# A change to a kernel

A Trainium2 kernel in Tile. Each change is traced through the code before it is run; then its result is given, and at the end why.

## The inputs

From the reference program:

~~~python
kernel_name = 'mk_adj_ffn_d1_adj_256_a23c91'
def setup_inputs(seed: int = 0):
    np.random.seed(seed)
    _w = jnp.asarray
    def _rec_inputs():
        import jax
        import jax.numpy as jnp
        _gk = jax.random.key(seed)
        x = -0.000929 + 1 * jax.random.normal(jax.random.fold_in(_gk, 1), (4096, 256), jnp.float32)
        _w = (1.0 + jnp.arange(4096, dtype=jnp.float32)) ** -0.5
        _w = _w / _w.mean()
        _pij = jnp.clip(0.0078125 * _w[:, None] * _w[None, :], 0.0, 1.0)
        _a = jax.random.uniform(jax.random.fold_in(_gk, 2), (4096, 4096)) < _pij
        adj = _a.astype(jnp.int32)
        return x, adj
    x, adj = _rec_inputs()
    def _L0_gnn_setup():
        import jax, jax.numpy as jnp
        import numpy as np
        N, IN_DIM, OUT_DIM, HEADS = (4096, 256, 256, 4)
        HEAD_DIM = OUT_DIM // HEADS
        NEG_INF = -9000000000000000.0
        LN_EPS = 1e-05
        key = jax.random.key(seed)
        ks = jax.random.split(key, 8)
        x = jax.random.normal(ks[0], (N, IN_DIM), dtype=jnp.float32)
        adj = jax.random.randint(ks[1], (N, N), 0, 2, dtype=jnp.int32)
        W = jax.random.normal(ks[2], (HEADS, IN_DIM, HEAD_DIM), dtype=jnp.float32) * (1.0 / np.sqrt(IN_DIM))
        a1 = jax.random.normal(ks[3], (HEADS, HEAD_DIM), dtype=jnp.float32) * (1.0 / np.sqrt(2 * HEAD_DIM))
        a2 = jax.random.normal(ks[4], (HEADS, HEAD_DIM), dtype=jnp.float32) * (1.0 / np.sqrt(2 * HEAD_DIM))
        Wr = jax.random.normal(ks[5], (IN_DIM, OUT_DIM), dtype=jnp.float32) * (1.0 / np.sqrt(IN_DIM))
        br = jax.random.normal(ks[6], (OUT_DIM,), dtype=jnp.float32) * 0.01
        gamma = jnp.ones((OUT_DIM,), dtype=jnp.float32)
        beta = jnp.zeros((OUT_DIM,), dtype=jnp.float32)
        return {'x': x, 'adj': adj, 'W': W, 'a1': a1, 'a2': a2, 'Wr': Wr, 'br': br, 'gamma': gamma, 'beta': beta}
    _L0_gnn_all = _L0_gnn_setup()
    _L0_gnn_in = {k: v for k, v in _L0_gnn_all.items() if k in ('W', 'a1', 'a2', 'Wr', 'br', 'gamma', 'beta', )}
    del _L0_gnn_all
    def _L0_ffn_setup():
        import jax, jax.numpy as jnp
        import numpy as np
        TOP_K = 2
        key = jax.random.key(seed)
        ks = jax.random.split(key, 4)
        B, L, D, H, E = (8, 4096, 256, 1024, 8)
        s = 0.02
        return {'x': jax.random.normal(ks[0], (B, L, D), jnp.float32), 'Wg': jax.random.normal(ks[1], (D, E), jnp.float32) * s, 'bg': jnp.zeros((E,), jnp.float32), 'W1': jax.random.normal(ks[2], (E, D, H), jnp.float32) * s, 'b1': jnp.zeros((E, H), jnp.float32), 'W2': jax.random.normal(ks[3], (E, H, D), jnp.float32) * s, 'b2': jnp.zeros((E, D), jnp.float32)}
    _L0_ffn_all = _L0_ffn_setup()
    _L0_ffn_in = {k: v for k, v in _L0_ffn_all.items() if k in ('Wg', 'bg', 'W1', 'b1', 'W2', 'b2', )}
    del _L0_ffn_all
    return {
        "x": x,
        "adj": adj,
        "L0_gnn_W": _L0_gnn_in["W"],
        "L0_gnn_a1": _L0_gnn_in["a1"],
        "L0_gnn_a2": _L0_gnn_in["a2"],
        "L0_gnn_Wr": _L0_gnn_in["Wr"],
        "L0_gnn_br": _L0_gnn_in["br"],
        "L0_gnn_gamma": _L0_gnn_in["gamma"],
        "L0_gnn_beta": _L0_gnn_in["beta"],
        "L0_ffn_Wg": _L0_ffn_in["Wg"],
        "L0_ffn_bg": _L0_ffn_in["bg"],
        "L0_ffn_W1": _L0_ffn_in["W1"],
        "L0_ffn_b1": _L0_ffn_in["b1"],
        "L0_ffn_W2": _L0_ffn_in["W2"],
        "L0_ffn_b2": _L0_ffn_in["b2"],
    }
~~~

## The kernel

This version passes the check below. Parts that the changes do not touch are left out, as marked.

~~~python
from contextlib import ExitStack
from functools import partial
import concourse.bass as bass
import concourse.tile as tile
from concourse import bass_isa, mybir
from concourse._compat import with_exitstack
from concourse.bass import ts
from concourse.masks import make_identity
F32 = mybir.dt.float32
I32 = mybir.dt.int32
BF16 = mybir.dt.bfloat16
AF = mybir.ActivationFunctionType
OP = mybir.AluOpType
AX = mybir.AxisListType
PSUM = bass.MemoryType.PSUM
P = 128
EPS = 1e-5
SLOPE = 0.2
SPREAD = 40.0
BIG = 1e30
TINY = 1e-27
# ... lines 22 to 28 stand in the diff
    return bass.AP(tensor=vec.tensor, offset=vec.offset, ap=[[0, P], [1, n]])
@with_exitstack
def gat_then_moe(
    ctx: ExitStack,
    tc: tile.TileContext,
    x: bass.AP,
    adjT: bass.AP,
    W: bass.AP,
    a1: bass.AP,
    a2: bass.AP,
    Wr: bass.AP,
    br: bass.AP,
    gamma: bass.AP,
    beta: bass.AP,
    Wg: bass.AP,
    bg: bass.AP,
    W1: bass.AP,
    b1: bass.AP,
    W2: bass.AP,
    b2: bass.AP,
    out: bass.AP,
):
    nc = tc.nc
    N, D = x.shape
    H, _, K = W.shape
    E, _, F = W1.shape
    NT = N // P
    DC = D // P
    FC = F // P
    B = 512
    NB = N // B
    HB = 2
    R = HB * B
# ... lines 62 to 66 left out
    KT = -(-N // TT)
    LAG = 6
    W_1, W_2, ID, FIRST, RW = D, D + 1, D + 2, D + 3, D + 4
    TB = B // P
    HK = H * K
    Q = 32
    const = ctx.enter_context(tc.tile_pool(name="const", bufs=1))
    small = ctx.enter_context(tc.tile_pool(name="small", bufs=3))
    ident = const.tile([P, P], F32)
    make_identity(nc, ident)
    made = nc.cur_bb.bb.instructions[-1]
    lists = nc.dram_tensor("lists", [E * LIST, RW], F32, kind="Internal").ap()
    parts = nc.dram_tensor("parts", [NB, H, B], F32, kind="Internal").ap()
    residual = nc.dram_tensor("residual", [N, D], F32, kind="Internal").ap()
# ... lines 81 to 96 left out
    before = const.tile([P, P], BF16)
    all1 = const.tile([P, P], BF16)
    nc.vector.memset(all1, 1.0)
    steps = numbers("steps", [P, KT], [[TT, KT]])
# ... lines 101 to 104 left out
    def made_of_numbers():
        nc.vector.tensor_scalar(before, ahead, 0.0, None, op0=OP.is_gt)
        nc.vector.tensor_copy(token16, token[:, :2])
    others = const.tile([CH, E], F32)
    def rows_of(mat, b):
        return mat[ts(b, B), :].rearrange("(t p) d -> p t d", p=P)
    def rstd_of(var, n, part=1.0):
        v = small.tile([P, n], F32, tag="v", name="v")
        nc.vector.tensor_scalar(v, var, part, EPS, op0=OP.mult, op1=OP.add)
        s = small.tile([P, n], F32, tag="s", name="s")
        nc.scalar.activation(s, v, AF.Sqrt)
        r = small.tile([P, n], F32, tag="r", name="r")
        nc.vector.reciprocal(r, s)
        q = small.tile([P, n], F32, tag="q", name="q")
        nc.vector.tensor_tensor(q, r, r, OP.mult)
# ... lines 120 to 137 stand in the diff
        for t in range(TB):
            st = small.tile([P, 6], F32, tag="st", name="st")
            nc.vector.bn_stats(st, src[:, t, :])
            nc.vector.bn_aggr(mv[:, t, :], st)
        return mv
    def sums_of(name, n=TB):
        return small.tile([P, n], F32, tag=name, name=name)
    def squares(square, src, off, junk):
        for t in range(TB):
            nc.scalar.activation(
                junk[:, t, :], src[:, t, :], AF.Square, bias=off[:, t : t + 1],
                accum_out=square[:, t : t + 1],
            )
    def means(total):
        off = sums_of("off", HB * TB)
        nc.vector.tensor_scalar(off, total, -1.0 / D, None, op0=OP.mult)
        return off
    moe = ctx.enter_context(tc.tile_pool(name="moe", bufs=1))
    fin = ctx.enter_context(tc.tile_pool(name="fin", bufs=1))
    ps = ctx.enter_context(tc.tile_pool(name="ps", bufs=1, space=PSUM))
# ... lines 158 to 161 left out
    def large(name):
        return home[0].tile([P, TB, D], F32, tag="large", name=name, bufs=3)
    def first_large(name):
        return fin.tile([P, TB, D], F32, tag="first", name=name, bufs=2)
    def loaded(name):
        return fin.tile([P, TB, D], F32, tag="loaded", name=name, bufs=2)
    def residuals(name):
        return fin.tile([P, TB, D], F32, tag="residual", name=name, bufs=1)
    def bank(shape, name):
        return ps.tile(shape, F32, tag="bank", name=name, bufs=3)
# ... lines 172 to 191 left out
            "rows": moe_tile(f"rows{tag}", [P, width]),
# ... lines 193 to 209 left out
    def plan(t, width, n, tiles, used):
        wide = [P, width, E]
# ... lines 212 to 236 left out
            nc.vector.tensor_reduce(t["rows"], past, AX.X, OP.add)
            nc.vector.tensor_tensor(place, place, t["rows"], OP.add)
        nc.vector.tensor_scalar(place, place, float(TT), None, op0=OP.mult)
        nc.vector.tensor_tensor(past, own, n.unsqueeze(1).to_broadcast(wide), OP.mult)
        nc.vector.tensor_reduce(t["rows"], past, AX.X, OP.add)
        nc.vector.tensor_tensor(t["rows"], t["rows"], place, OP.subtract)
# ... lines 243 to 359 left out
    ordered, strict = [False], [False]
    def order_of(ins):
        if ordered[0] or strict[0]:
            queue(ins)
        return ins.ins
# ... lines 365 to 370 left out
    def load_rows_of(t, i, xr):
        rows = t["parts"] * CH
        first = entry(t, 1, i, E * LIST - WT)
        ins = nc.sync.dma_start(
            xr, lists[bass.ds(first, rows), :].rearrange("(c p) d -> p c d", p=CH)
        ).ins
        for i in listed:
            after(ins, i, "rows of the tile")
    def load_blocks_of(t, i, xb, known):
        first = entry(t, 1, i, E * LIST - WT)
        rows = lists[bass.ds(first, t["parts"] * CH), :]
        begun = [nc.sync.dma_start(known, rows[:, D:].rearrange("(c p) d -> p c d", p=CH))]
        for c in range(DC):
            for a in range(P // Q):
                here = c * P + a * Q
                begun.append(nc.sync.dma_start(
                    xb[ts(a, Q), c], rows[:, here : here + Q].rearrange("(k p) d -> p k d", p=Q)
                ))
        for ins in begun:
            for i in listed:
                after(ins.ins, i, "rows of the tile")
    def load_first(t, i, w1):
        e = entry(t, 0, i, E - 1)
        nc.sync.dma_start(w1, W1[bass.ds(e, 1)].rearrange("o (c p) f -> p (o c) f", p=P))
    def turn_rows_of(xr, xT):
        for c in range(DC):
            pt = bank([P, TT], "pt")
            for k in range(TT // CH):
                order_of(nc.tensor.transpose(pt[:, ts(k, CH)], xr[:, k, ts(c, P)], ident))
            if c % 2 == 0 or strict[0] or (ordered[0] and given_out):
                nc.scalar.copy(xT[:, c, :], pt)
            else:
                nc.vector.tensor_copy(xT[:, c, :], pt)
    given_out = []
    with ExitStack() as layer:
        gat = layer.enter_context(tc.tile_pool(name="gat", bufs=1))
# ... lines 407 to 423 stand in the diff
            nc.gpsimd.dma_start(gam, over_partitions(gamma, D))
            nc.gpsimd.dma_start(bet, over_partitions(beta, D))
            nc.gpsimd.dma_start(b1r, b1.rearrange("e (c p) -> (e c) p", p=P))
        all1f = gat.tile([P, P], F32)
        nc.vector.memset(all1f, 1.0)
# ... lines 429 to 457 stand in the diff
        first_masks = first_masks.rearrange("p (t r) -> p t r", t=TB)
        first_adj = er1[:, 1].rearrange("p h r -> p (h r)").bitcast(I32)
        first_adj = first_adj.rearrange("p (t r) -> p t r", t=2)
        ha = gat.tile([P, NT, HK], F32)
        unit = gat.tile([P, NT, H, HB + 1], F32)
        nc.gpsimd.memset(unit, 0.0)
        sums = gat.tile([P, DC, NB], F32)
        eb = gat.tile([P, NT, H], F32)
        acc = [
            [
                ps.tile([P, B], F32, tag=f"acc{half}{i}", name=f"acc{half}{i}")
                for i in range(H // 2)
            ]
            for half in range(HB)
        ]
        den = ps.tile([P, B], F32, tag="den")
        nc.vector.memset(den, 0.0)
        turned = {}
# ... lines 476 to 484 stand in the diff
                for t in range(TB):
                    nc.sync.dma_start(xb[:, t, :], x[ts(t, P), :])
            else:
                nc.sync.dma_start(xb, rows_of(x, b))
            return xb
        def measured(b, xb=None):
            if xb is None:
                xb = rows_loaded(b)
# ... lines 493 to 501 stand in the diff
            nc.scalar.activation(
                xb[:, t, :], xb[:, t, :], AF.Identity, bias=off[:, t : t + 1],
                scale=r[:, t : t + 1],
            )
        def turn_row(pt, xb, t):
            for c in range(DC):
                ins = order_of(nc.tensor.transpose(
                    pt[c][:, ts(t, P)], xb[:, t, ts(c, P)], ident
                ))
            return ins
# ... lines 512 to 534 stand in the diff
            yield
            for t in range(TB):
                normal_row(found, t)
            yield
            pt = banks_turned()
            for t in range(TB):
                turn_row(pt, found[0], t)
# ... lines 542 to 554 stand in the diff
                nc.vector.memset(unit[:, here, :, 1], 1.0)
            for t0 in range(0, TB, 2):
                pair = range(t0, t0 + 2)
                phs = [bank([P, HK + 2 * H], "ph") for t in pair]
                for t in pair:
# ... lines 560 to 572 stand in the diff
                    ph = phs[t - t0]
                    mine = ha[:, b * TB + t, :].rearrange("p (h k) -> p h k", h=H)
                    h4 = ph[:, :HK].rearrange("p (h k) -> p h k", h=H)
                    if apart:
                        nc.vector.tensor_tensor(sc[:, t, :], ph[:, HK:], limits, OP.add)
                        ed = unit[:, b * TB + t, :, 1]
                        nc.scalar.activation(ed, sc[:, t, :H], AF.Exp, scale=SLOPE)
                        nc.vector.tensor_tensor(
                            mine, h4, ed.unsqueeze(2).to_broadcast([P, H, K]), OP.mult
                        )
# ... lines 583 to 594 stand in the diff
                nc.scalar.activation(eb[:, here, :], cols, AF.Exp, scale=1.0 - SLOPE)
                nc.vector.tensor_scalar(turn, rows, 0.0, None, op0=OP.max)
                nc.scalar.activation(part, part, AF.Exp, scale=SLOPE - 1.0)
            else:
                nc.vector.tensor_copy(eb[:, here, :], cols)
# ... lines 600 to 649 stand in the diff
            sp = small.tile([H * TB, P], F32, tag="sp", name="sp")
            nc.scalar.copy(sp, pp)
            queue_of.dma_start(
                parts[b].rearrange("h (t p) -> h t p", p=P),
                sp,
            )
        def load_rows(er, b, n, queue_of):
            queue_of.dma_start(
                er.rearrange("p s h r -> p (s h r)"), over_partitions(parts[b], n * H * B)
            )
        def mean_of_h():
            xm = small.tile([P, DC], F32, tag="xm", name="xm", bufs=1)
            nc.vector.tensor_reduce(xm, sums, AX.X, OP.add)
            nc.vector.tensor_scalar(xm, xm, 1.0 / N, None, op0=OP.mult)
            pm = bank([P, H // 2], "pm")
            for i in range(H // 2):
                for c in range(DC):
                    order_of(nc.tensor.matmul(
                        pm[:, i : i + 1], wall[:, c, ts(i, P)], xm[:, c : c + 1],
                        start=(c == 0), stop=(c == DC - 1),
                    ))
            nc.vector.tensor_scalar(hbar, pm, TINY, None, op0=OP.mult)
        def load_adj(pool, rows, j, n, bufs):
            at = pool.tile([P, n, len(rows)], I32, tag="adj", name="adj", bufs=bufs)
            nc.sync.dma_start(
                at,
                adjT[j * P : (j + n) * P, rows.start : rows.stop].rearrange(
                    "(t p) i -> p t i", p=P
                ),
            )
            return at
        def rows_of_head(w, j, half, h):
            for g in range(K // Q):
# ... lines 683 to 694 left out
        def attend(w, j, halves, sums_first=None):
# ... lines 696 to 709 left out
            if sums_first is None:
                sums_first = j in (0, NT - 1)
# ... lines 712 to 718 left out
        def route_rows(b, xe):
            n = xe.shape[1]
            turned_rows = []
            for g in range(0, n, TB):
                xT = large("xT").rearrange("p t d -> p (t d)")
                turned_rows.append(xT.rearrange("p (c i) -> p c i", c=DC))
                for c in range(DC):
                    pt = bank([P, B], "ptx")
# ... lines 727 to 733 left out
            for xT in turned_rows:
                pl = bank([P, P], "pl")
# ... lines 736 to 741 left out
                lTs.append(small.tile([P, P], F32, tag="lT", name="lT", bufs=2))
# ... lines 743 to 767 left out
                f = small.tile([P, n], F32, tag="first", name="first")
# ... lines 769 to 816 left out
            if b == 0:
# ... lines 818 to 829 left out
                po = bank([CH, E], "po")
                hit = home[0].tile([P, 2, E, CH], BF16, tag="large", name="hit", bufs=3)
# ... lines 832 to 845 left out
            for t in range(n):
                for k in range(2):
                    ins = nc.gpsimd.indirect_dma_start(
# ... lines 849 to 854 left out
        def finish_blocks(a):
# ... lines 856 to 894 left out
            off = means(total)
# ... lines 896 to 921 left out
            off = means(total)
# ... lines 923 to 935 left out
        def normal(into, src, off, r):
            for t in range(TB):
                nc.scalar.activation(
                    into[:, t, :], src[:, t, :], AF.Identity,
                    bias=off[:, t : t + 1], scale=r[:, t : t + 1],
                )
        def results_of(y, u, z):
# ... lines 943 to 948 left out
            for t in range(TB):
                for h in range(H):
                    nc.scalar.activation(
                        y[:, t, ts(h, K)], pts[t // 2][:, t % 2, ts(h, K)], AF.Copy,
                        scale=z[:, t, h : h + 1],
                    )
        def loads_of(b, room):
            xb, rb = loaded("xf"), room("rb")
# ... lines 957 to 979 left out
        def last_block(b, u, z, given, xe):
            xb, rb = given
            y = large("y")
            for t in range(0, TB, 2):
                pt = bank([P, 2, HK], "ptr")
# ... lines 985 to 998 left out
            ins = nc.vector.tensor_tensor(y, y, rb, OP.add).ins
# ... lines 1000 to 1003 left out
            mv = moments(y)
# ... lines 1005 to 1008 left out
            r, _ = root_of(mv[:, :, 1], TB)
            for t in range(TB):
                nc.vector.scalar_tensor_tensor(
                    y[:, t, :], y[:, t, :], r[:, t : t + 1], xb[:, t, :],
                    op0=OP.mult, op1=OP.add,
                )
            nc.gpsimd.dma_start(rows_of(out, b), y)
            mv = moments(y)
            r, _ = root_of(mv[:, :, 1], TB)
            for t in range(TB):
                nc.vector.tensor_scalar(
                    xe[:, t, :D], y[:, t, :], mv[:, t, 0:1], r[:, t : t + 1],
                    op0=OP.subtract, op1=OP.mult,
                )
            for _ in range(4):
                yield
            yield from route_rows(b, xe)
        def first_tile():
            plan_early()
            load_rows_of(early, 0, xr0)
            load_first(early, 0, w10)
        def turn_first():
            turn_rows_of(xr0, xT0)
        def gelu_next(known):
            nc.scalar.activation(warm, known, AF.Gelu)
        def fresh():
            last[0] = None
            listed.clear()
        def load_mask(a, j):
            at = load_adj(gat, range(a * R, (a + 1) * R), j, 1, 3)
            am = gat.tile([P, R], BF16, tag="am", name="am", bufs=3)
            mask_of(at[:, 0], am)
# ... lines 1041 to 1087 stand in the diff
                    mine = range(b * B, (b + 1) * B)
                    rows, top = er0[:, 0], er0[:, 1]
                    load_rows(er0[:, :1], b, 1, nc.scalar)
                    nc.vector.memset(top, -BIG)
                    for j in range(NT):
                        if j % 2 == 0:
                            at = load_adj(work, mine, j, 2, 2)
                        off = work.tile([P, B], F32, tag="off", name="off", bufs=1)
                        nc.vector.tensor_scalar(
                            off, at[:, j % 2, :], 0.0, -BIG, op0=OP.is_le, op1=OP.mult
                        )
                        for h in range(H):
                            nc.vector.scalar_tensor_tensor(
                                top[:, h, :], off, eb[:, j, h : h + 1], top[:, h, :],
# ... lines 1102 to 1105 left out
                    nc.vector.tensor_tensor(mx, mx, rows, OP.add)
                    nc.vector.scalar_tensor_tensor(
                        mx, mx, SLOPE, mx, op0=OP.mult, op1=OP.max
                    )
                    for j in range(NT):
                        if j % 2 == 0:
                            at = load_adj(work, mine, j, 2, 2)
                        off = work.tile([P, B], F32, tag="off", name="off", bufs=1)
                        nc.vector.tensor_scalar(
                            off, at[:, j % 2, :], 0.0, -BIG, op0=OP.is_le, op1=OP.mult
                        )
                        w = work.tile(full, F32, tag="w", name="w", bufs=2)
                        for h in range(H):
                            nc.vector.tensor_scalar(
                                w[:, h, :], rows[:, h, :], eb[:, j, h : h + 1], None,
                                op0=OP.add,
                            )
                        nc.vector.scalar_tensor_tensor(
                            w, w, SLOPE, w, op0=OP.mult, op1=OP.max
                        )
                        nc.vector.tensor_tensor(w, w, mx, OP.subtract)
                        nc.vector.tensor_tensor(
                            w, w, off.unsqueeze(1).to_broadcast(full), OP.add
                        )
                        nc.scalar.activation(w, w, AF.Exp)
                        attend({b % HB: [w[:, h, :] for h in range(H)]}, j, [b % HB])
                    if b % HB == HB - 1 and b + 1 < NB:
                        for _ in finish_blocks(b // HB):
# ... lines 1134 to 1140 left out
        if next(ways) == 1:
            with tc.tile_pool(name="sep", bufs=2) as work:
                def weigh(er, am, j, halves):
                    these = slice(halves[0], halves[-1] + 1)
                    mask = am.rearrange("p (s r) -> p s r", s=HB)
                    w = [[] for half in range(HB)]
                    for h in range(H):
                        wh = work.tile([P, HB, B], F32, tag="w", name="w", bufs=10)
                        nc.vector.scalar_tensor_tensor(
                            wh[:, these], er[:, these, h], eb[:, j, h : h + 1], mask[:, these],
                            op0=OP.max, op1=OP.min,
                        )
                        for half in range(HB):
                            w[half].append(wh[:, half])
                    return w
                both = list(range(HB))
                ers = [er0, er1]
                er = er0
                pending = None
# ... lines 1160 to 1186 stand in the diff
                for a in range(NR):
                    later = None
                    for j in range(0 if a else TB, NT):
                        attend(
                            weigh(er, load_mask(a, j), j, both), j, both,
                            False if (a, j) == (NR - 1, NT - 1) else None,
                        )
                        if a == 0:
                            prepare_at(TB + j)
                        if pending:
                            next(pending, None)
                        if a == 1 and j == 1:
                            turn_biases()
                        if a + 1 == NR and j == 3:
                            first_tile()
                        if a + 1 == NR and j == 29:
                            turn_first()
                            gelu_next(xT0[:, DC - 1, :1])
                        if j == 20 and a + 1 < NR:
                            later = ers[(a + 1) % 2]
                            load_rows(later, (a + 1) * HB, HB, nc.scalar)
                    if a == 0:
                        mean_of_h()
                    er = later
                    if a + 1 < NR:
                        pending = finish_blocks(a)
                        next(pending)
                strict[0] = False
        for _ in ways:
            pass
    work = ctx.enter_context(tc.tile_pool(name="ffn", bufs=2))
# ... lines 1218 to 1241 left out
    def prepare(job):
# ... lines 1243 to 1248 left out
        bias = work.tile([P, FC], F32, tag="bias", name="bias", bufs=3)
# ... lines 1250 to 1271 left out
        job.update(bias=bias, ids=ids, share=share)
    def turn(job):
# ... lines 1274 to 1281 left out
        xT = work.tile([P, DC, nch * CH], F32, tag="xT", name="xT")
# ... lines 1283 to 1290 left out
    def up(job, xT):
        nch = job["nch"]
        hT = work.tile([P, FC, nch * CH], F32, tag="hT", name="hT")
        for f in range(FC):
            tag = ("acc00", "acc10", "acc01")[turns[0] % 3]
            ph = ps.tile([P, nch * CH], F32, tag=tag, name="ph")
# ... lines 1297 to 1308 left out
    def down(job, hT):
        w2, ids, share, nch, b2b = (job[k] for k in ("w2", "ids", "share", "nch", "b2b"))
        b2s = []
        for k in range(nch):
            bufs, mine = (2, "_last") if job["last"] else (4, "")
            b2s.append(work.tile([CH, D], F32, tag="b2s" + mine, name="b2s", bufs=bufs))
            with tc.issue_after(job["gelu"]):
                nc.scalar.activation(b2s[k], b2b, AF.Identity, scale=share[:, k : k + 1])
        for k in range(nch):
            if optional[0]:
                po = bank([CH, D], "po")
            else:
                po = ps.tile([CH, D], F32, tag=("acc11", "den")[rounds[0] % 2], name="po")
# ... lines 1322 to 1347 left out
    ordered[0] = True
# ... lines 1349 to 1381 left out
    xT = turn(job)
    for i in range(len(todo)):
# ... lines 1384 to 1390 left out
        if nxt:
            xT = turn(nxt)
# ... lines 1393 to 1421 left out
def kernel(**inputs):
# ... lines 1423 to 1427 left out
    for name in _INS:
# ... lines 1429 to 1431 left out
        args.append(
            nc.dram_tensor(f"in_{name}", a.shape, mybir.dt.from_np(a.dtype), kind="ExternalInput").ap()
        )
    args.append(nc.dram_tensor("out_0", inputs["x"].shape, F32, kind="ExternalOutput").ap())
# ... lines 1436 to 1439 left out
~~~

## The check

Each version is built for the chip and then run in the instruction-level simulator with its race detector on. The run must end, and the outputs must be finite and agree with the reference within bounds. A version can fail by a data race, a semaphore race, a deadlock, NaN or inf, wrong values, a read of memory that it has not written, or a refusal by the build. The simulator fills memory that was never written with NaN and refuses most reads of bytes that still belong to an earlier tile. Tile gives a tile its slot at its first write; tiles of one tag take their slots in the order in which the code first writes them, while other ready work may be reordered; a deadlock over slots is found when the kernel is built. The race detector takes semaphore waits and drains, with what follows from them, as order. Queue order serves between TensorE's matmuls and transposes, except in the row-tile case below; on another engine it does not order a compute instruction's write after an earlier compute instruction's read, whatever the distance. It also counts as data races, when nothing orders them, two engines on one PSUM bank and 32-partition quadrant, reads included; two matmuls from different row tiles of one tiling mode into one bank and quadrant; and two Pool instructions in which different Q7 cores both read or both write the same 16 partitions, the cores being counted from each operand's start partition. A wait on an engine's compute instruction covers its earlier compute instructions. Most reads of SBUF or PSUM bytes last written under another tensor's name are refused, padding included.

## Change 1, to the kernel above

~~~diff
--- before.py
+++ after.py
@@ -22,7 +22,6 @@
 CH = P
 TT = 2 * CH
 WT = 3 * CH
-WARM = 37
 LIST = 36 * CH
 PLACE = (2, 3, 0, 1)
 def over_partitions(vec, n):
@@ -120,18 +119,20 @@
         nc.vector.scalar_tensor_tensor(q, q, -0.5, v, op0=OP.mult, op1=OP.mult)
         nc.vector.scalar_tensor_tensor(r, q, 1.5, r, op0=OP.add, op1=OP.mult)
         return r
-    def root_of(var, n, part=1.0, steps=3):
+    def root_of(var, n, part=1.0, steps=3, sign=1, r=None):
         v = small.tile([P, n], F32, tag="v", name="v")
         nc.vector.tensor_scalar(v, var, part, EPS, op0=OP.mult, op1=OP.add)
-        r = small.tile([P, n], F32, tag="r", name="r")
+        if r is None:
+            r = small.tile([P, n], F32, tag="r", name="r")
         nc.vector.tensor_scalar(
             r.bitcast(I32), v.bitcast(I32), -0.5, 1597463007.0, op0=OP.mult, op1=OP.add
         )
         q = small.tile([P, n], F32, tag="q", name="q")
-        for _ in range(steps):
+        for i in range(steps):
+            way = sign if i + 1 == steps else 1
             nc.vector.tensor_tensor(q, r, r, OP.mult)
-            nc.vector.scalar_tensor_tensor(q, q, -0.5, v, op0=OP.mult, op1=OP.mult)
-            nc.vector.scalar_tensor_tensor(r, q, 1.5, r, op0=OP.add, op1=OP.mult)
+            nc.vector.scalar_tensor_tensor(q, q, -0.5 * way, v, op0=OP.mult, op1=OP.mult)
+            nc.vector.scalar_tensor_tensor(r, q, 1.5 * way, r, op0=OP.add, op1=OP.mult)
         return r, v
     def moments(src):
         mv = small.tile([P, TB, 2], F32, tag="mv", name="mv")
@@ -407,17 +408,26 @@
         wall = gat.tile([P, DC, HK + 2 * H], F32)
         wr = gat.tile([P, DC, D], F32)
         brm = gat.tile([P, D], F32)
-        ab = large("ab").rearrange("p t d -> p (t d)")[:, : 2 * HK]
-        ab = ab.rearrange("p (s k) -> p s k", s=2)
-        nc.scalar.dma_start(ab[:, 0], over_partitions(a1, HK))
-        nc.scalar.dma_start(ab[:, 1], over_partitions(a2, HK))
         for c in range(DC):
             nc.scalar.dma_start(
                 wall[:, c, :HK].rearrange("p (h k) -> p h k", h=H),
                 W[:, ts(c, P), :].rearrange("h p k -> p h k"),
             )
-        nc.scalar.dma_start(wr, Wr.rearrange("(c p) d -> p c d", p=P))
-        nc.scalar.dma_start(brm, over_partitions(br, D))
+        columns = gat.tile([P, 2, 2], F32)
+        for side, vec in enumerate((a1, a2)):
+            nc.scalar.dma_start(
+                columns[:, :, side],
+                bass.AP(tensor=vec.tensor, offset=vec.offset, ap=[[1, P], [P, 2]]),
+            )
+        heads = gat.tile([P, 2, 2, H], F32)
+        nc.gpsimd.memset(heads, 0.0)
+        for i in range(2):
+            for q in range(2):
+                nc.gpsimd.tensor_copy(
+                    heads[ts(q, K), i, :, 2 * i + q], columns[ts(q, K), i, :]
+                )
+        nc.gpsimd.dma_start(wr, Wr.rearrange("(c p) d -> p c d", p=P))
+        nc.gpsimd.dma_start(brm, over_partitions(br, D))
         def rest_of_loads():
             nc.gpsimd.dma_start(wg[:, :, :E], Wg.rearrange("(c p) e -> p c e", p=P))
             nc.gpsimd.dma_start(bgb, over_partitions(bg, E))
@@ -429,29 +439,38 @@
         limits = gat.tile([P, 2 * H], F32)
         limit = limits[:, H:]
         flag = gat.tile([P, 1], I32)
-        def scores_weights():
+        def weights_turned():
+            pt = bank([P, 2, DC, P], "ptw")
+            for i in range(2):
+                for c in range(DC):
+                    order_of(nc.tensor.transpose(pt[:, i, c], wall[:, c, ts(i, P)], ident))
+            wT = large("wT").rearrange("p t d -> p (t d)")[:, : 2 * DC * P]
+            wT = wT.rearrange("p (i c d) -> p i c d", i=2, c=DC)
+            nc.scalar.copy(wT, pt)
+            return wT
+        def scores_weights(wT):
+            pw = bank([P, DC, 2 * H], "pw")
             for c in range(DC):
-                pr = large("wa").rearrange("p t d -> p (t d)")[:, : 2 * HK]
-                pr = pr.rearrange("p (s k) -> p s k", s=2)
-                nc.vector.tensor_tensor(
-                    pr, wall[:, c : c + 1, :HK].to_broadcast([P, 2, HK]), ab, OP.mult
-                )
-                nc.vector.tensor_reduce(
-                    wall[:, c, HK:], pr.rearrange("p s (h k) -> p (s h) k", h=H), AX.X, OP.add
-                )
+                for i in range(2):
+                    order_of(nc.tensor.matmul(
+                        pw[:, c], wT[:, i, c], heads[:, i].rearrange("p s h -> p (s h)"),
+                        start=(i == 0), stop=(i == 1),
+                    ))
+            nc.vector.tensor_copy(wall[:, :, HK:], pw)
+        def limits_found():
             sq = gat.tile([P, DC, H], F32)
             nc.vector.tensor_tensor(sq, wall[:, :, HK : HK + H], wall[:, :, HK : HK + H], OP.mult)
             pl = bank([P, H], "plim")
             for c in range(DC):
-                nc.tensor.matmul(pl, all1f, sq[:, c, :], start=(c == 0), stop=(c == DC - 1))
-            r, v = root_of(pl, H, 1.01 * D, steps=1)
+                order_of(nc.tensor.matmul(
+                    pl, all1f, sq[:, c, :], start=(c == 0), stop=(c == DC - 1)
+                ))
+            r, v = root_of(pl, H, 1.09 * D, steps=0)
+            nc.vector.scalar_tensor_tensor(limits[:, :H], v, -1.0, r, op0=OP.mult, op1=OP.mult)
             nc.vector.tensor_tensor(limit, v, r, OP.mult)
-            nc.vector.tensor_scalar(limits[:, :H], limit, -1.0, None, op0=OP.mult)
             wide = gat.tile([P, 1], F32)
             nc.vector.tensor_reduce(wide, limit, AX.X, OP.max)
-            marks["flag"] = nc.vector.tensor_scalar(
-                flag, wide, 0.5 * SPREAD, None, op0=OP.is_le
-            ).ins
+            nc.vector.tensor_scalar(flag, wide, 0.5 * SPREAD, None, op0=OP.is_le)
         er0 = gat.tile([P, HB, H, B], F32)
         er1 = gat.tile([P, HB, H, B], F32)
         first_masks = er1[:, 0].rearrange("p h r -> p (h r)").bitcast(BF16)
@@ -476,9 +495,9 @@
         def warm_up(n):
             idle = acc[1][1]
             for i in range(n):
-                nc.tensor.matmul(
+                order_of(nc.tensor.matmul(
                     idle, all1, all1[:, :1].to_broadcast([P, B]), start=(i == 0), stop=(i == n - 1)
-                )
+                ))
         def rows_loaded(b):
             xb = loaded("xb")
             if b == 0:
@@ -493,9 +512,9 @@
             mv = moments(xb)
             r, _ = root_of(mv[:, :, 1], TB)
             off = sums_of("off")
-            marks["off"] = nc.vector.scalar_tensor_tensor(
+            nc.vector.scalar_tensor_tensor(
                 off, mv[:, :, 0], -1.0, r, op0=OP.mult, op1=OP.mult
-            ).ins
+            )
             return xb, r, off
         def normal_row(found, t):
             xb, r, off = found
@@ -512,23 +531,65 @@
         def banks_turned():
             return [bank([P, B], f"pt{c}") for c in range(DC)]
         def keep_turned(b, pt):
-            xT = (first_large if b < 2 else large)("xT")
-            xT = xT.rearrange("p t d -> p (t d)").rearrange("p (c i) -> p c i", c=DC)
+            if b in turned:
+                xT = turned[b]
+            else:
+                xT = (first_large if b < 2 else large)("xT")
+                xT = xT.rearrange("p t d -> p (t d)").rearrange("p (c i) -> p c i", c=DC)
             for c in range(DC):
-                marks[f"turned{b}"] = nc.scalar.activation(
+                nc.scalar.activation(
                     xT[:, c, :], pt[c], AF.Copy, accum_out=sums[:, c, b : b + 1]
-                ).ins
+                )
             turned[b] = xT
+        def turn_block(b, xb):
+            pt = banks_turned()
+            for t in range(TB):
+                turn_row(pt, xb, t)
+            keep_turned(b, pt)
         def norm_block(b, found=None):
             found = found or measured(b)
-            pt = banks_turned()
             for t in range(TB):
                 normal_row(found, t)
-                ins = turn_row(pt, found[0], t)
-                if b == 0 and t % 2:
-                    with tc.issue_after(ins):
-                        warm_up(5 - t)
-            keep_turned(b, pt)
+            turn_block(b, found[0])
+        def centred_first():
+            warm_up(12)
+            wT = weights_turned()
+            warm_up(2)
+            xb = rows_loaded(0)
+            xT = first_large("xT").rearrange("p t d -> p (t d)").rearrange("p (c i) -> p c i", c=DC)
+            turned[0] = xT
+            mv = small.tile([P, TB, 2], F32, tag="mv", name="mv")
+            for t in range(TB):
+                st = small.tile([P, 6], F32, tag="st", name="st")
+                nc.vector.bn_stats(st, xb[:, t, :])
+                nc.vector.bn_aggr(mv[:, t, :], st)
+                nc.scalar.activation(
+                    xb[:, t, :], xb[:, t, :], AF.Identity, bias=mv[:, t, 0:1], scale=-1.0
+                )
+            for pair in range(TB // 2):
+                pt = bank([P, DC, 2, P], "pt")
+                for k in range(2):
+                    for c in range(DC):
+                        order_of(nc.tensor.transpose(
+                            pt[:, c, k], xb[:, 2 * pair + k, ts(c, P)], ident
+                        ))
+                    if pair + k == 0:
+                        scores_weights(wT)
+                    else:
+                        warm_up(2)
+                (nc.scalar.copy, nc.vector.tensor_copy)[pair == 0](
+                    xT[:, :, ts(pair, 2 * P)], pt.rearrange("p c k i -> p c (k i)")
+                )
+            r, _ = root_of(mv[:, :, 1], TB, sign=-1, r=gat.tile([P, TB], F32, name="grow"))
+            return xb, r
+        def sums_first(xb, r):
+            for c in range(DC):
+                po = bank([P, 1], "po")
+                for t in range(TB):
+                    order_of(nc.tensor.matmul(
+                        po, xb[:, t, ts(c, P)], r[:, t : t + 1], start=(t == 0), stop=(t == TB - 1)
+                    ))
+                nc.vector.tensor_copy(sums[:, c, 0:1], po)
         fetched = {}
         def norm_steps(b):
             found = measured(b, fetched.pop(b))
@@ -542,13 +603,38 @@
             keep_turned(b, pt)
             if b + 1 < NB:
                 fetched[b + 1] = rows_loaded(b + 1)
+        def residual_pair(b, rb, t0):
+            pr = bank([P, 2, D], "pr")
+            for k in range(2):
+                for c in range(DC):
+                    order_of(nc.tensor.matmul(
+                        pr[:, k, :], turned[b][:, c, ts(t0 + k, P)], wr[:, c, :],
+                        start=(c == 0), stop=(c == DC - 1),
+                    ))
+            if b in grown:
+                for k in range(2):
+                    nc.vector.scalar_tensor_tensor(
+                        rb[:, t0 + k, :], pr[:, k, :], grown[b][:, t0 + k : t0 + k + 1], brm,
+                        op0=OP.mult, op1=OP.add,
+                    )
+            else:
+                nc.vector.tensor_tensor(
+                    rb[:, t0 : t0 + 2, :], pr, brm.unsqueeze(1).to_broadcast([P, 2, D]), OP.add
+                )
+        def residual_steps(b):
+            rb = residuals("rb")
+            for t0 in range(0, TB, 2):
+                residual_pair(b, rb, t0)
+                yield
+            nc.gpsimd.dma_start(rows_of(residual, b), rb)
         def project_block(b, apart):
             for _ in project_steps(b, apart):
                 pass
-        def project_steps(b, apart):
+        grown = {}
+        def project_steps(b, apart, both=True):
             xT = turned[b]
             sc = small.tile([P, TB, 2 * H], F32, tag="sc", name="sc")
-            rb = residuals("rb")
+            rb = residuals("rb") if both else None
             here = slice(b * TB, (b + 1) * TB)
             cols, rows = sc[:, :, :H], sc[:, :, H:]
             if not apart:
@@ -560,13 +646,6 @@
                     for c in range(DC):
                         order_of(nc.tensor.matmul(
                             phs[t - t0], xT[:, c, ts(t, P)], wall[:, c, :],
-                            start=(c == 0), stop=(c == DC - 1),
-                        ))
-                pr = bank([P, 2, D], "pr")
-                for t in pair:
-                    for c in range(DC):
-                        order_of(nc.tensor.matmul(
-                            pr[:, t - t0, :], xT[:, c, ts(t, P)], wr[:, c, :],
                             start=(c == 0), stop=(c == DC - 1),
                         ))
                 for t in pair:
@@ -583,12 +662,11 @@
                     else:
                         nc.vector.tensor_copy(sc[:, t, :], ph[:, HK:])
                         nc.scalar.copy(mine, h4)
-                nc.vector.tensor_tensor(
-                    rb[:, t0 : t0 + 2, :], pr,
-                    brm.unsqueeze(1).to_broadcast([P, 2, D]), OP.add,
-                )
-                yield
-            nc.gpsimd.dma_start(rows_of(residual, b), rb)
+                if both:
+                    residual_pair(b, rb, t0)
+                yield
+            if both:
+                nc.gpsimd.dma_start(rows_of(residual, b), rb)
             part = small.tile([P, H, TB], F32, tag="part", name="part")
             turn = part.rearrange("p h t -> p t h")
             if apart:
@@ -600,50 +678,57 @@
                 nc.vector.tensor_copy(turn, rows)
             if strict[0]:
                 yield
-            store_parts(b, part, nc.scalar if b == 1 else nc.gpsimd)
-        def project_first():
+            if both:
+                store_parts(b, part, nc.gpsimd)
+            else:
+                spread_parts(part, er0[:, 1])
+        def project_first(r):
             sc = small.tile([P, TB, 2 * H], F32, tag="sc", name="sc")
             cols, rows = sc[:, :, :H], sc[:, :, H:]
-            phs = [acc[t // 2][t % 2][:, : HK + 2 * H] for t in range(TB)]
-            for t in range(TB):
-                for c in range(DC):
-                    nc.tensor.matmul(
-                        phs[t], turned[0][:, c, ts(t, P)], wall[:, c, :],
-                        start=(c == 0), stop=(c == DC - 1),
+            part = small.tile([P, H, TB], F32, tag="part", name="part")
+            for pair in range(TB // 2):
+                two = slice(2 * pair, 2 * pair + 2)
+                ed = unit[:, two, :, 1]
+                for k in range(2):
+                    t = 2 * pair + k
+                    ph = acc[pair][k][:, : HK + 2 * H]
+                    for c in range(DC):
+                        order_of(nc.tensor.matmul(
+                            ph, turned[0][:, c, ts(t, P)], wall[:, c, :],
+                            start=(c == 0), stop=(c == DC - 1),
+                        ))
+                if pair == 0:
+                    limits_found()
+                for k in range(2):
+                    t = 2 * pair + k
+                    nc.vector.scalar_tensor_tensor(
+                        sc[:, t], acc[pair][k][:, HK : HK + 2 * H], r[:, t : t + 1], limits,
+                        op0=OP.mult, op1=OP.add,
                     )
-                nc.vector.tensor_tensor(sc[:, t], phs[t][:, HK:], limits, OP.add)
-            part = small.tile([P, H, TB], F32, tag="part", name="part")
-            nc.vector.tensor_scalar(
-                part.rearrange("p h t -> p t h"), rows, 0.0, None, op0=OP.max
-            )
-            nc.scalar.activation(part, part, AF.Exp, scale=SLOPE - 1.0)
-            store_parts(0, part, nc.sync)
-            ed = unit[:, :TB, :, 1]
-            nc.scalar.activation(ed, cols, AF.Exp, scale=SLOPE)
-            nc.scalar.activation(eb[:, :TB, :], cols, AF.Exp, scale=1.0 - SLOPE)
-        def factor_first():
-            ed = unit[:, :TB, :, 1]
-            phs = [acc[t // 2][t % 2][:, : HK + 2 * H] for t in range(TB)]
-            for t in range(TB):
-                marks["h"] = nc.vector.tensor_tensor(
-                    ha[:, t, :].rearrange("p (h k) -> p h k", h=H),
-                    phs[t][:, :HK].rearrange("p (h k) -> p h k", h=H),
-                    ed[:, t].unsqueeze(2).to_broadcast([P, H, K]), OP.mult,
-                ).ins
-        def residual_first():
-            rb = residuals("rb")
-            for t in range(0, TB, 2):
-                pr = bank([P, 2, D], "pr")
+                if pair == 1:
+                    nc.vector.tensor_scalar(
+                        part.rearrange("p h t -> p t h"), rows, 0.0, None, op0=OP.max
+                    )
+                    nc.scalar.activation(part, part, AF.Exp, scale=SLOPE - 1.0)
+                nc.scalar.activation(ed, cols[:, two], AF.Exp, scale=SLOPE)
+                nc.scalar.activation(eb[:, two, :], cols[:, two], AF.Exp, scale=1.0 - SLOPE)
                 for k in range(2):
-                    for c in range(DC):
-                        nc.tensor.matmul(
-                            pr[:, k, :], turned[0][:, c, ts(t + k, P)], wr[:, c, :],
-                            start=(c == 0), stop=(c == DC - 1),
-                        )
-                nc.vector.tensor_tensor(
-                    rb[:, t : t + 2, :], pr, brm.unsqueeze(1).to_broadcast([P, 2, D]), OP.add
-                )
-            nc.gpsimd.dma_start(rows_of(residual, 0), rb)
+                    t = 2 * pair + k
+                    nc.vector.scalar_tensor_tensor(
+                        ha[:, t, :].rearrange("p (h k) -> p h k", h=H),
+                        acc[pair][k][:, :HK].rearrange("p (h k) -> p h k", h=H),
+                        r[:, t : t + 1], ed[:, k].unsqueeze(2).to_broadcast([P, H, K]),
+                        op0=OP.mult, op1=OP.mult,
+                    )
+            return part
+        def spread_parts(part, er):
+            for h in range(H):
+                pe = bank([P, B], "pe")
+                for t in range(TB):
+                    order_of(nc.tensor.transpose(
+                        pe[:, ts(t, P)], part[:, h, t : t + 1].to_broadcast([P, P]), ident
+                    ))
+                nc.scalar.copy(er[:, h], pe)
         def store_parts(b, part, queue_of):
             pp = bank([H * TB, P], "pp")
             order_of(nc.tensor.transpose(pp, part.rearrange("p h t -> p (h t)"), ident))
@@ -1041,47 +1126,46 @@
             return am
         def mask_of(at, am):
             nc.scalar.activation(am, at, AF.Relu, scale=2.0)
-        warm_up(WARM)
         warm = gat.tile([P, 1], F32)
         nc.scalar.activation(warm, tiny, AF.Exp)
-        marks = {}
-        norm_block(0)
+        ordered[0] = True
+        xb, r = centred_first()
+        grown[0] = r
+        ats = [load_adj(gat, range(R), 0, 1, 3)]
         second = rows_loaded(1)
-        with tc.issue_after(marks["off"]):
-            scores_weights()
-        project_first()
-        with tc.issue_after(marks["off"]):
-            ats = [load_adj(gat, range(R), j, 1, 3) for j in range(2)]
-            nc.sync.dma_start(first_adj, adjT[2 * P : 4 * P, :R].rearrange("(t p) i -> p t i", p=P))
-        with tc.issue_after(marks["turned0"]):
-            for j in range(2):
-                mask_of(ats[j][:, 0], first_masks[:, j])
-        with tc.issue_after(marks["flag"]):
-            second = measured(1, second)
-            nc.vector.tensor_scalar(brm, brm, -1.0, None, op0=OP.add)
-            made_of_numbers()
-        with tc.issue_after(marks["off"]):
-            factor_first()
-        with tc.issue_after(marks["h"]):
-            residual_first()
-            norm_block(1, second)
-        load_rows(er0[:, :1], 0, 1, nc.sync)
-        with tc.issue_after(marks["turned0"]):
-            rest_of_loads()
+        ats.append(load_adj(gat, range(R), 1, 1, 3))
+        nc.sync.dma_start(first_adj, adjT[2 * P : 4 * P, :R].rearrange("(t p) i -> p t i", p=P))
+        part = project_first(r)
+        sums_first(xb, r)
+        for j in range(2):
+            mask_of(ats[j][:, 0], first_masks[:, j])
+        spread_parts(part, er0[:, 0])
+        second = measured(1, second)
+        nc.vector.tensor_scalar(brm, brm, -1.0, None, op0=OP.add)
+        made_of_numbers()
+        rest_of_loads()
+        ordered[0] = False
         separate = nc.values_load(
             flag[0:1, 0:1], min_val=0, max_val=1,
             skip_runtime_bounds_check_because="a comparison gives 0 or 1",
         )
-        tc.switch_hint({e: separate for e in (mybir.EngineType.PE, mybir.EngineType.DVE, mybir.EngineType.Activation, mybir.EngineType.Pool, mybir.EngineType.SP)}, 2, "way")
+        engines = mybir.EngineType
+        tc.switch_hint(
+            {
+                e: separate
+                for e in (engines.PE, engines.DVE, engines.Activation, engines.Pool, engines.SP)
+            },
+            2, "way",
+        )
         fresh()
         ways = tc.Switch(separate, 2, hint="way")
         if next(ways) == 0:
             with tc.tile_pool(name="gen", bufs=2) as work:
                 home[0] = work
                 full = [P, H, B]
+                grown.clear()
                 for b in range(NB):
-                    if b > 1:
-                        norm_block(b)
+                    norm_block(b, second if b == 1 else None)
                     project_block(b, False)
                 mean_of_h()
                 for b in range(NB):
@@ -1160,27 +1244,39 @@
                 strict[0] = True
                 norms, steps_of = {}, {}
                 fetched[2] = rows_loaded(2)
+                grown[0] = r
+                for t in range(TB):
+                    normal_row(second, t)
                 def prepare_at(s):
-                    for b in range(1, NB):
-                        first = {1: 0, 2: TB}.get(b, TB * b)
-                        if b > 1 and first - 3 <= s < first:
+                    if s == 0:
+                        turn_block(1, second[0])
+                        steps_of[1] = project_steps(1, True, False)
+                    if 0 < s < TB:
+                        next(steps_of[1], None)
+                    if s == TB - 2:
+                        next(steps_of[1])
+                    for b in range(2):
+                        first = TB - 1 + 2 * b
+                        if first <= s < first + 3:
+                            if s == first:
+                                steps_of["r", b] = residual_steps(b)
+                            next(steps_of["r", b], None)
+                    for b in range(2, NB):
+                        first = TB * b
+                        if first - 3 <= s < first:
                             if b not in norms:
                                 norms[b] = norm_steps(b)
                             next(norms[b], None)
-                        if first <= s < first + (3 if b == 1 else 4):
+                        if first <= s < first + 4:
                             if s == first:
                                 steps_of[b] = project_steps(b, True)
                             next(steps_of[b], None)
-                            if b == 1 and s == first + 1:
-                                next(steps_of[b])
                 for j in range(TB):
                     am = first_masks[:, j]
                     if j > 1:
                         mask_of(first_adj[:, j - 2], am)
                     attend(weigh(er, am, j, [0]), j, [0])
                     prepare_at(j)
-                    if j == 2:
-                        load_rows(er[:, 1:], 1, 1, nc.sync)
                 for j in range(TB):
                     prepare_at(TB + j)
                     attend(weigh(er, first_masks[:, j], j, [1]), j, [1])
~~~

### Trace

1. The hunks, in order.
- `WARM` is removed.
- `root_of` gains `sign` and `r`.
- The a1/a2 broadcasts become `columns` and `heads`; the `wr` and `brm` loads move to the Pool queue.
- `scores_weights` moves to TensorE (tags `bank`, `large`), and `limits_found` uses `steps=0`.
- `warm_up` goes through `order_of`, and the marks go away.
- `keep_turned` reuses `turned[b]` when it exists. Among the new functions are `turn_block`, `centred_first`, `sums_first`, `residual_pair` and `residual_steps`.
- `project_steps` gains `both`, `project_first(r)` is rewritten, and `spread_parts` replaces the DRAM round trip for blocks 0 and 1.
- The main sequence runs ordered. The general branch normalises all blocks again, and the separate branch reschedules blocks 0 and 1.

2. Is the sign right in `root_of(..., sign=-1)`? In the last trip q = 0.5·v·r², then r = (q − 1.5)·r, which is minus the usual Newton step. `centred_first` stores mean − x through `bias=mv[:, t, 0:1], scale=-1.0`. The negative r times that is (x − mean)·rstd. `project_first` multiplies each projection by `r[:, t : t + 1]`, and `residual_pair` does so while 0 is in `grown`. `sums_first` contracts the rows with r, giving the sum of normalised rows. The values agree.

3. Is the cruder limit still a bound? With `steps=0` the seed is off by roughly 3.4 % either way. sqrt(1.09) is 1.044, and 1.044 · 0.966 is about 1.008, above 1. `limits[:, :H]` is −v·r and `limit` is v·r, and both are written before `project_first` reads `limits`.

4. Do `columns` and `heads` index correctly? `ap=[[1, P], [P, 2]]` reads element 128i + p, which is head 2i + p//64. The copy puts partitions 64q to 64q+63 into column 2i + q, the same head. `wT[:, i, c]` has the pair's 128 features on partitions and 128 input dims on columns. Summing i = 0, 1 gives `pw[:, c]` of [128, 8], which matches `wall[:, c, HK:]`.

5. Can the Pool memset and the copies clash? The memset's core 4 writes partitions 64–79, while a copy with q = 1 starts at 64, so its core 0 writes 64–79. The Trainium skill's GPSIMD Engine Reference says consecutive Pool instructions are no barrier between Q7 cores. A wait is needed, and Tile traces this write-after-write on `heads` and generates the semaphores. No printed line shows the wait itself, so a small risk stays.

6. Do the banks fit? `ptw` is 2·2·128 = 512 fp32, one bank, and each `pt` of a pair is also 512. Tag `bank` has three slots. The order is ptw, pt0, pw, pt1: ptw, pt0 and pw take three, and pt1 takes ptw's slot after the `wT` copy. That copy needs only ptw. `pl` follows once pt0 has been copied. `idle` is `acc[1][1]`; `project_first` starts it afresh with `start=(c == 0)` at t = 3. The ordered TensorE queue finds no cycle here.

7. Which tile does `keep_turned` use in each branch? Before the switch, `centred_first` sets `turned[0]`. The code then traces `if next(ways) == 0:` and afterwards `if next(ways) == 1:` in one Python run, so dictionaries survive from the first body into the second.

In the general body `home[0] = work`, the pool named `gen`.
- b = 0: `if b in turned` holds, and the existing tile is rewritten, as intended.
- b = 1: not in `turned`, so `first_large` gives the second slot of tag `first`.
- b = 2: `large("xT")` takes a tile of tag `large`, bufs=3, from `gen`, and `turned[2]` keeps it.
- b = 3 to 7: the same, so `turned[2]` to `turned[7]` are six tiles of `gen`.

8. Are those entries dropped before the other body? `fresh()` resets `last` and `listed` only. `grown.clear()` clears `grown`. The printed `project_steps` reads `xT = turned[b]` without popping. Lines 1134–1140 are left out, as are the bodies of `finish_blocks`; no printed line clears `turned`. The passing code needed `turned[1]`, made before the switch, in the separate body, so a full clear in unchanged lines would have broken it.

9. Now the separate body. At s = 0, `turn_block(1, second[0])` finds `turned[1]`, a tile of `fin`, which is still open. At s = 5, 6 and 7, `norm_steps(2)` runs and ends in `keep_turned(2, pt)`. Now `2 in turned` holds, so the scalar activation writes `turned[2]`, a tile of the closed pool `gen`, where formerly a fresh `large("xT")` was made. `project_steps(2, True)` then reads it. The middle trip b = 5 and the last b = 7 do the same.

10. What does that do to the slots? Tile releases a tile after all its accessors. The accessors of `turned[2]`, `turned[3]` and `turned[4]` now include instructions of the separate body, which is traced after the whole general body. In the general body those three fill all three `large` slots of `gen`. The first write of `turned[5]` there needs a slot whose release lies behind the later body, and that body cannot be scheduled before the earlier one ends. The release of `gen` is held the same way. That is a cycle over slots, found at the build. Should the builder instead reject an access to a tile of a closed pool, the ending would be a refusal.

11. Does `second` add another? It is read in both bodies, so it holds one of two `loaded` slots through the general body. The other goes from `xb` to b = 0, then 2, 3 and on; `xb` is free after `sums_first`, and each of the others once its block is turned. With any free slot usable, this alone closes.

12. `spread_parts(part, er0[:, 1])`: four transposes of [P, P] broadcasts fill a 512-column bank, and every output row gets the 128 values of column t. Row order t·128 + p matches the old `h t p` layout, so the values hold.

13. Weighing: the arithmetic closes, and the Pool overlap is a lesser risk. The stale `turned` entries are met on every schedule, before any simulation. The forecast is a deadlock over the `large` slots of `gen` at the build, with a refusal over the closed pool the nearest alternative.

Verdict before the run: it deadlocks (chance of passing: 10 in 100).

### Result

The version deadlocked.

~~~text
DeadlockException: Deadlock detected!
  line 1532, in kernel: with tile.TileContext(nc) as tc:
~~~

## Trying a fix

Steps 7 to 10 found it: `DeadlockException`, raised under line 1532's `tc` context at the build, names no tag, but fits `turned[2]` to `turned[7]` holding `large` slots of `gen`. Only block 0 needs the reuse in `keep_turned`, so the test there must say so.

~~~diff
--- before.py
+++ after.py
@@ -532,6 +532,6 @@
             return [bank([P, B], f"pt{c}") for c in range(DC)]
         def keep_turned(b, pt):
-            if b in turned:
-                xT = turned[b]
+            if b == 0:
+                xT = turned[0]
             else:
                 xT = (first_large if b < 2 else large)("xT")
~~~

Blocks 2 to 7 again take a fresh `large` tile in each body, and block 1 a fresh `first` tile, whose slot the general body has given up by then; block 0 keeps its one tile. The risk left is `second`: it holds one of two `loaded` slots through the general body. If the unprinted `finish_blocks` needs both at once, a deadlock remains. Passing is somewhat likelier than not. Chance of passing: 60 in 100.

The patched version passed the check.

The patched version passes, though not run on a chip, so reuse limited to block 0 cures the fault and gives up no part of the change. The pass also settles the doubt over `second`: its `loaded` slot does not block the build. That doubt rested in part on the left-out body of `finish_blocks`. The run names no tag. Dropping the stale entries before the separate body, with `turned[0]` kept, is another place to mend.

## Why change 1 failed

The deciding rule is how Tile releases slots: a tile keeps its slot until its last traced access, and both branch bodies are traced in one Python pass, the general one first. The passing kernel carried the same dictionary across the branches, but its `keep_turned` always made a fresh tile, so the separate body got new tiles for blocks 2 to 7 before it read them.

On a chip. The build stops while the instructions are being ordered, so no program exists and nothing reaches a chip.

The trace in hindsight. The forecast was right. Steps 7 to 10 decided it.

Recounted: `norm_steps(2)` is stepped at s = 5, 6 and 7; 1.044 · 0.966 is about 1.008; the bank order ptw, pt0, pw, pt1 fits three slots.

Step 8 infers from left-out lines that nothing clears `turned`; the repair, which makes the later bodies ignore its old entries from block 1 on, supports it. Step 10 left a refusal over the closed pool open; the result settles it as a deadlock. Step 10 also names two holds, the three `large` slots and the release of `gen`; the patch removes both and the message names neither, so the runs do not tell which one the build met first. Step 5 left a doubt over `heads`; the patched version keeps it and passes.

To carry over. When a helper starts to reuse a tile found in a Python dictionary, follow that dictionary through every branch body traced after it: an entry left by one body and used in the next ties its slot to accesses there. Count such entries against the tag's `bufs`, and check that the pool they come from is still open where the later body uses them.
